# A change to a kernel

A Trainium2 kernel in Tile. Each change is traced through the code before it is run; then its result is given, and at the end why.

## The inputs

From the reference program:

~~~python
kernel_name = 'mk_sandwich_d1_jaxref_r4_4ece8e'
~~~

The reference program's inputs, by name, type and shape:

~~~text
L0_attn_x: float32 [16, 512, 256]
L0_attn_in_proj_w: float32 [1288, 256]
L0_attn_conv_w: float32 [768, 4]
L0_attn_conv_b: float32 [768]
L0_attn_dt_bias: float32 [8]
L0_attn_A_log: float32 [8]
L0_attn_D: float32 [8]
L0_attn_norm_w: float32 [512]
L0_attn_out_proj_w: float32 [256, 512]
L0_ffn_W1: float32 [1024, 256]
L0_ffn_b1: float32 [1024]
L0_ffn_W2: float32 [256, 1024]
L0_ffn_b2: float32 [256]
~~~

## The kernel

This version passes the check below.

~~~python
from contextlib import ExitStack
import concourse.bass as bass
import concourse.tile as tile
from concourse import mybir
from concourse.masks import make_identity
from concourse._compat import with_exitstack
F32 = mybir.dt.float32
BF16 = mybir.dt.bfloat16
AF = mybir.ActivationFunctionType
ALU = mybir.AluOpType
AX = mybir.AxisListType
PSUM = bass.MemoryType.PSUM
P = 128
L = 512
NC = L // P
DM = 256
DI = 512
NST = 128
NH = 8
HD = 64
CONV = DI + 2 * NST
NCV = CONV // P
DPROJ = 2 * DI + 2 * NST + NH
NJ = DI // P
FF = 1024
NF = FF // P
EPS = 1e-5
ATANH = [1.0 / k for k in (17, 15, 13, 11, 9, 7, 5, 3)]
@with_exitstack
def mamba_ffn_kernel(
    ctx: ExitStack,
    tc: tile.TileContext,
    x: bass.AP,
    w_in: bass.AP,
    conv_w: bass.AP,
    conv_b: bass.AP,
    dt_bias: bass.AP,
    a_log: bass.AP,
    d_skip: bass.AP,
    norm_w: bass.AP,
    w_out: bass.AP,
    w1: bass.AP,
    b1: bass.AP,
    w2: bass.AP,
    b2: bass.AP,
    out: bass.AP,
):
    nc = tc.nc
    NB = x.shape[0]
    const = ctx.enter_context(tc.tile_pool(name="const", bufs=1))
    io = ctx.enter_context(tc.tile_pool(name="io", bufs=3))
    sa = ctx.enter_context(tc.tile_pool(name="sa", bufs=2))
    three = ctx.enter_context(tc.tile_pool(name="three", bufs=3))
    one = ctx.enter_context(tc.tile_pool(name="one", bufs=1))
    big = ctx.enter_context(tc.tile_pool(name="big", bufs=4))
    sb = ctx.enter_context(tc.tile_pool(name="sb", bufs=2))
    small = ctx.enter_context(tc.tile_pool(name="small", bufs=3))
    dram = ctx.enter_context(tc.tile_pool(name="dram", bufs=2, space=bass.MemoryType.DRAM))
    ps_a = ctx.enter_context(tc.tile_pool(name="ps_a", bufs=4, space=PSUM))
    ps_tr = ctx.enter_context(tc.tile_pool(name="ps_tr", bufs=2, space=PSUM))
    ps_c = ctx.enter_context(tc.tile_pool(name="ps_c", bufs=2, space=PSUM))
    xin = {}
    def load_x(b):
        xt = io.tile([P, NC, DM], F32, tag="xin", name=f"xin_{b}")
        nc.sync.dma_start(xt, x[b].rearrange("(c p) d -> p c d", p=P))
        xin[b] = xt
    load_x(0)
    ident = const.tile([P, P], F32)
    make_identity(nc, ident)
    ones = const.tile([P, P], F32)
    nc.gpsimd.memset(ones, 1.0)
    incl = const.tile([P, P], F32)
    nc.gpsimd.affine_select(
        out=incl, in_=ones, compare_op=ALU.is_ge, fill=0.0, base=0,
        pattern=[[1, P]], channel_multiplier=-1,
    )
    after = const.tile([P, P], F32)
    nc.gpsimd.affine_select(
        out=after, in_=ones, compare_op=ALU.is_gt, fill=0.0, base=0,
        pattern=[[-1, P]], channel_multiplier=1,
    )
    rhs_e = const.tile([P, NC, NH, P], BF16)
    lhs_e = const.tile([P, NC, P], BF16)
    def exponent_constants():
        nc.gpsimd.affine_select(
            out=rhs_e[:, 0], in_=rhs_e[:, 0], compare_op=ALU.is_ge, fill=-1e30, base=126,
            pattern=[[0, NH], [1, P]], channel_multiplier=-2,
        )
        yield 1.0
        for j in range(3):
            nc.gpsimd.affine_select(
                out=rhs_e[:, 0], in_=rhs_e[:, 0], compare_op=ALU.not_equal, fill=-1.0, base=-j,
                pattern=[[-3, NH], [0, P]], channel_multiplier=1,
            )
            yield 1.0
        for j in range(2):
            nc.gpsimd.affine_select(
                out=lhs_e, in_=lhs_e, compare_op=ALU.not_equal, fill=1.0, base=126 - j,
                pattern=[[0, NC], [1, P]], channel_multiplier=-2,
            )
            yield 1.0
        nc.gpsimd.memset(lhs_e[0:27], 1.0)
        for c in range(1, NC):
            nc.scalar.copy(rhs_e[:, c], rhs_e[:, 0])
            yield 1.0
    mhalf = const.tile([P, NC], F32)
    nc.gpsimd.memset(mhalf, -0.5)
    win_sb = const.tile([P, 2, DI + CONV], F32)
    win_v = w_in.rearrange("(k p) n -> p k n", p=P)
    nc.sync.dma_start(win_sb[:, :, DI:], win_v[:, :, DI : DI + CONV])
    cw_sb = const.tile([P, NCV, 4], F32)
    nc.scalar.dma_start(cw_sb, conv_w)
    cb_sb = const.tile([P, NCV], F32)
    nc.scalar.dma_start(cb_sb, conv_b)
    nc.sync.dma_start(win_sb[:, :, 0:DI], win_v[:, :, 0:DI])
    wdt_sb = const.tile([P, 2, 32], F32)
    nc.gpsimd.memset(wdt_sb, 0.0)
    nc.sync.dma_start(wdt_sb[:, :, 0:NH], win_v[:, :, DI + CONV :])
    dtb = const.tile([P, 1], F32)
    nc.gpsimd.memset(dtb, 0.0)
    for b in range(1, min(3, NB)):
        load_x(b)
    alog = const.tile([P, NH], F32)
    nc.scalar.dma_start(alog, a_log.partition_broadcast(P))
    dsk = const.tile([P, NJ], F32)
    for q in range(2):
        nc.scalar.dma_start(
            dsk[q * HD : (q + 1) * HD, :],
            d_skip.rearrange("(j q) -> q j", q=2)[q].partition_broadcast(HD),
        )
    nw_sb = const.tile([P, DI // P], F32)
    nc.scalar.dma_start(nw_sb, norm_w)
    b1_sb = const.tile([P, NF], F32)
    nc.scalar.dma_start(b1_sb, b1)
    b2_sb = const.tile([P, DM], F32)
    nc.scalar.dma_start(b2_sb, b2.partition_broadcast(P))
    wo_sb = const.tile([P, DI // P, DM], F32)
    nc.sync.dma_start(wo_sb, w_out.rearrange("(k p) n -> p k n", p=P))
    w1_in = one.tile([P, NF, L], F32, tag="hT", name="w1_in")
    w1_sb = w1_in[:, 0 : 2 * FF // L, :].rearrange("p f t -> p (f t)").rearrange(
        "p (k n) -> p k n", k=2
    )
    nc.sync.dma_start(w1_sb, w1.rearrange("(k p) n -> p k n", p=P))
    w1_bf = const.tile([P, 2, FF], BF16)
    w2_sb = const.tile([P, NF, DM], F32)
    nc.sync.dma_start(w2_sb, w2.rearrange("(k p) n -> p k n", p=P))
    for c in range(NC):
        nc.sync.dma_start(dtb[32 * c : 32 * c + NH, :], dt_bias.rearrange("(h o) -> h o", o=1))
    negA = const.tile([P, NH], F32)
    nc.scalar.activation(negA, alog, AF.Exp)
    nc.vector.tensor_scalar_mul(negA, negA, -1.0)
    x3p_0 = one.tile([P, 3, 2, L], BF16, tag="x3p", name="low_2")
    ternaries = {
        1: (w1_sb, w1_in[:, 4:8, :].rearrange("p f t -> p (f t)"), w1_bf),
        2: (w2_sb, x3p_0.rearrange("p j k t -> p (j k t)")[:, 0 : 4 * L], w2_sb),
    }
    halves = {}
    def scales():
        for k in range(DI // P):
            nc.scalar.activation(
                wo_sb[:, k, :], wo_sb[:, k, :], AF.Copy, scale=nw_sb[:, k : k + 1]
            )
        for n, (w, low, _) in ternaries.items():
            part = small.tile([P, 1], F32, tag="tpart", name=f"tpart_{n}")
            nc.vector.tensor_reduce(part, w, AX.XY, ALU.add, apply_absolute_value=True)
            yield 2.0
            tot = ps_tr.tile([P, 512], F32, tag="tr", name=f"ttot_{n}")
            nc.tensor.matmul(tot[:, 0:1], ones, part, start=True, stop=True)
            half = const.tile([P, 1], F32, name=f"thalf_{n}")
            nc.vector.tensor_scalar(half, tot[:, 0:1], 1.0 / (DM * FF), 1e-8, ALU.mult, ALU.max)
            nc.vector.tensor_scalar_mul(half, half, 0.5)
            nhalf = const.tile([P, 1], F32, name=f"tnhalf_{n}")
            nc.vector.tensor_scalar_mul(nhalf, half, -1.0)
            flat = w.rearrange("p k n -> p (k n)")
            for j in range(4):
                at = slice(j * 512, (j + 1) * 512)
                nc.gpsimd.tensor_scalar(low[:, at], flat[:, at], nhalf, None, ALU.is_lt)
            halves[n] = half
            yield 1.0
    def ternary(n):
        w, low, dst = ternaries[n]
        flat, to = w.rearrange("p k n -> p (k n)"), dst.rearrange("p k n -> p (k n)")
        for j in range(4):
            at = slice(j * 512, (j + 1) * 512)
            nc.vector.scalar_tensor_tensor(
                to[:, at], flat[:, at], halves[n], low[:, at], ALU.is_gt, ALU.subtract
            )
            yield 1.0
    class Norm:
        def __init__(self, src, name):
            self.src = src
            self.st = small.tile([P, NC, 6], F32, tag="st", name=f"st_{name}")
            self.mv = small.tile([P, NC, 2], F32, tag="mv", name=f"mv_{name}")
            self.rs = small.tile([P, NC], F32, tag="rs", name=f"rs_{name}", bufs=4)
            self.off = small.tile([P, NC], F32, tag="off", name=f"off_{name}", bufs=6)
        def stats(self, *chunks):
            for c in chunks:
                nc.vector.bn_stats(self.st[:, c, :], self.src[:, c, :])
                nc.vector.bn_aggr(self.mv[:, c, :], self.st[:, c, :])
        def scale(self, lo, hi):
            rs = self.rs[:, lo:hi]
            nc.vector.tensor_scalar_add(rs, self.mv[:, lo:hi, 1], EPS)
            nc.gpsimd.tensor_tensor(rs, rs, mhalf[:, lo:hi], ALU.pow)
        def offset(self, lo, hi):
            nc.vector.tensor_scalar_mul(self.off[:, lo:hi], self.mv[:, lo:hi, 0], -1.0)
            self.scale(lo, hi)
            nc.gpsimd.tensor_tensor(
                self.off[:, lo:hi], self.off[:, lo:hi], self.rs[:, lo:hi], ALU.mult
            )
        def shift(self, lo, hi, more=None):
            self.scale(lo, hi)
            nc.gpsimd.tensor_tensor(
                self.off[:, lo:hi], self.mv[:, lo:hi, 0], self.rs[:, lo:hi], ALU.mult
            )
            if more is not None:
                nc.gpsimd.tensor_tensor(
                    self.off[:, lo:hi], self.off[:, lo:hi], more[:, lo:hi], ALU.add
                )
        def normal(self, dst, *chunks):
            for c in chunks:
                nc.scalar.activation(
                    dst[:, c, :], self.src[:, c, :], AF.Identity,
                    bias=self.off[:, c : c + 1], scale=self.rs[:, c : c + 1],
                )
        def apply(self, dst, *chunks):
            for c in chunks:
                nc.vector.tensor_scalar(
                    dst[:, c, :], self.src[:, c, :], self.rs[:, c : c + 1],
                    self.off[:, c : c + 1], ALU.mult, ALU.subtract,
                )
    def transposed(dst, src, name):
        for k in range(2):
            pt = ps_tr.tile([P, 512], F32, tag="tr", name=f"pt_{name}_{k}")
            for c in range(NC):
                nc.tensor.transpose(
                    pt[:, c * P : (c + 1) * P], src[:, c, k * P : (k + 1) * P], ident
                )
            nc.scalar.copy(dst[:, k, :], pt)
    def heads(t):
        return t.rearrange("p (h d) -> p h d", h=NH)
    def stage_a(b, kinds):
        x1, x1T = normed.pop(b)
        xbc = sa.tile([P, NCV, L], F32, tag="xbc", name=f"xbc_{b}")
        zs = three.tile([P, NJ, L], F32, tag="zs", name=f"zs_{b}")
        dt = sa.tile([P, NC, NH], F32, tag="dt", name=f"dt_{b}")
        seqs[b] = dict(x1=x1, dt=dt, xbc=xbc, zs=zs)
        late = []
        def block(m):
            pm = ps_a.tile([P, L], F32, tag="a", name=f"pm_{b}_{m}")
            for k in range(2):
                nc.tensor.matmul(
                    pm, win_sb[:, k, DI + m * P : DI + (m + 1) * P], x1T[:, k, :],
                    start=(k == 0), stop=(k == 1),
                )
            cv = sb.tile([P, L], F32, tag="cv", name=f"cv_{b}_{m}", bufs=3)
            nc.scalar.activation(cv, pm, AF.Copy, scale=cw_sb[:, m, 3:4])
            for j in range(1, 4):
                nc.vector.scalar_tensor_tensor(
                    cv[:, j:], pm[:, 0 : L - j], cw_sb[:, m, 3 - j : 4 - j], cv[:, j:],
                    ALU.mult, ALU.add,
                )
            while late:
                late.pop()()
            late.append(
                lambda: nc.scalar.activation(
                    xbc[:, m, :], cv, AF.Silu, bias=cb_sb[:, m : m + 1]
                )
            )
        def z_block(j):
            pz = ps_a.tile([P, L], F32, tag="a", name=f"pz_{b}_{j}")
            for k in range(2):
                nc.tensor.matmul(
                    pz, win_sb[:, k, j * P : (j + 1) * P], x1T[:, k, :],
                    start=(k == 0), stop=(k == 1),
                )
            nc.scalar.activation(zs[:, j, :], pz, AF.Silu)
        def dt_rows():
            pq = ps_a.tile([P, L], F32, tag="a", name=f"pq_{b}")
            for k in range(2):
                for c in range(NC):
                    nc.tensor.matmul(
                        pq[32 * c : 32 * (c + 1), 0:P], wdt_sb[:, k, :],
                        x1T[:, k, c * P : (c + 1) * P], start=(k == 0), stop=(k == 1),
                    )
            rows = small.tile([P, P], F32, tag="dtr", name=f"dtr_{b}", bufs=1)
            nc.scalar.activation(rows, pq[:, 0:P], AF.Identity, bias=dtb)
            return rows
        def dt_turned(rows):
            pq = ps_a.tile([P, L], F32, tag="a", name=f"pqt_{b}")
            nc.tensor.transpose(pq[:, 0:P], rows, ident)
            nc.vector.tensor_copy(
                dt, pq[:, 0:P].rearrange("p (c h) -> p c h", c=NC)[:, :, 0:NH]
            )
            neg = small.tile([P, NC * NH], F32, tag="sp_n", name=f"sp_n_{b}")
            df = dt.rearrange("p c h -> p (c h)")
            nc.vector.scalar_tensor_tensor(neg, df, -1.0, df, ALU.mult, ALU.min)
            nc.vector.tensor_scalar_min(neg, neg, -1e-7)
            seqs[b]["neg"] = neg
        blocks, zs_left = list(range(NCV)), list(range(NJ))
        for kind in kinds:
            if kind == "b":
                block(blocks.pop(0))
                yield 1.72
            elif kind == "z":
                z_block(zs_left.pop(0))
                yield 1.72
            elif kind == "d":
                rows = dt_rows()
                yield 0.6
            else:
                dt_turned(rows)
                yield 0.3
        seqs[b].update(late=late, block=block)
    def stage_a5(b):
        seqs[b].pop("block")(NCV - 1)
        yield 1.72
    def stage_a6(b):
        for act in seqs[b].pop("late"):
            act()
        yield 0.1
    def stage_a1(b):
        s = seqs[b]
        while s["late"]:
            s["late"].pop()()
        s["sil"] = small.tile([P, NC * NH], F32, tag="sp_s", name=f"sp_s_{b}")
        nc.scalar.activation(s["sil"], s["neg"], AF.Silu)
        yield 0.1
    def stage_a0(b):
        norm = Norm(xin[b], f"a{b}")
        norm.stats(0, 1)
        yield 0.2
        norm.stats(2, 3)
        norm.offset(0, NC)
        yield 0.4
        x1 = three.tile([P, NC, DM], F32, tag="x1", name=f"x1_{b}")
        norm.normal(x1, 0, 1, 2, 3)
        normed[b] = x1
        yield 0.4
    def stage_t0(b):
        x1 = normed[b]
        x1T = one.tile([P, 2, L], F32, tag="x1T", name=f"x1T_{b}")
        transposed(x1T, x1, f"a{b}")
        normed[b] = x1, x1T
        yield 0.9
    def stage_a2(b):
        W = NC * NH
        dt, neg, sil = seqs[b]["dt"], seqs[b].pop("neg"), seqs[b].pop("sil")
        df = dt.rearrange("p c h -> p (c h)")
        z = small.tile([P, W], F32, tag="sp_z", name=f"sp_z_{b}", bufs=1)
        nc.vector.scalar_tensor_tensor(z, neg, 2.0, sil, ALU.mult, ALU.subtract)
        nc.vector.reciprocal(z, z)
        nc.vector.tensor_mul(z, z, sil)
        e = small.tile([P, W], F32, tag="sp_e", name=f"sp_e_{b}", bufs=1)
        nc.vector.tensor_mul(e, z, z)
        yield 0.15
        acc = small.tile([P, W], F32, tag="sp_a", name=f"sp_a_{b}", bufs=1)
        nc.vector.tensor_scalar_mul(acc, e, ATANH[0])
        for k in ATANH[1:4]:
            nc.vector.scalar_tensor_tensor(acc, acc, k, e, ALU.add, ALU.mult)
        yield 0.15
        for k in ATANH[4:]:
            nc.vector.scalar_tensor_tensor(acc, acc, k, e, ALU.add, ALU.mult)
        yield 0.15
        nc.vector.scalar_tensor_tensor(acc, acc, 1.0, z, ALU.add, ALU.mult)
        nc.vector.tensor_scalar_max(df, df, 0.0)
        nc.vector.scalar_tensor_tensor(df, acc, 2.0, df, ALU.mult, ALU.add)
        a = small.tile([P, NC, NH], F32, tag="a", name=f"a_{b}")
        nc.vector.tensor_tensor(a, dt, negA.unsqueeze(1).to_broadcast([P, NC, NH]), ALU.mult)
        yield 0.25
        sums_of(b, a)
        yield 0.3
    def sums_of(b, a):
        W = NC * NH
        af = a.rearrange("p c h -> p (c h)")
        pd = ps_tr.tile([P, 512], F32, tag="tr", name=f"pd_{b}")
        for i, tri in enumerate((after, ones)):
            nc.tensor.matmul(pd[:, i * W : (i + 1) * W], tri, af, start=True, stop=True)
        nc.tensor.matmul(pd[0:W, 2 * W : 2 * W + P], af, incl, start=True, stop=True)
        sums = small.tile([P, 2, W], F32, tag="sums", name=f"sums_{b}")
        nc.vector.tensor_copy(sums.rearrange("p i w -> p (i w)"), pd[:, 0 : 2 * W])
        pc = pd[0:W, 2 * W : 2 * W + P]
        cum = small.tile([W, P], F32, tag="dtr", name=f"cum_{b}", bufs=1)
        nc.scalar.copy(cum, pc)
        cp = small.tile([W, 3, P], BF16, tag="cp", name=f"cp_{b}", bufs=1)
        rest = small.tile([W, P], F32, tag="cr", name=f"cr_{b}", bufs=1)
        nc.vector.tensor_copy(cp[:, 0, :], pc)
        nc.vector.tensor_sub(rest, pc, cp[:, 0, :])
        nc.vector.tensor_copy(cp[:, 1, :], rest)
        nc.vector.tensor_sub(cp[:, 2, :], rest, cp[:, 1, :])
        away = dram.tile([NC, NH, 3, P], BF16, tag="away", name=f"away_{b}")
        nc.sync.dma_start(away.rearrange("c h j t -> (c h) j t"), cp)
        nc.sync.dma_start(
            lhs_e[0:24], away.rearrange("c h j t -> (h j) c t")
        )
        nc.sync.dma_start(
            rhs_e[24:27].rearrange("j c h t -> j (c h) t"),
            away.rearrange("c h j t -> j (c h) t"),
        )
        seqs[b].update(sums=sums, cum=cum)
    def stage_b0(b):
        s = seqs[b]
        s["dec"] = small.tile([P, 2, NC, NH], F32, tag="dec", name=f"dec_{b}")
        nc.scalar.activation(
            s["dec"].rearrange("p i c h -> p (i c h)"), s["sums"].rearrange("p i w -> p (i w)"),
            AF.Exp,
        )
        cum = s.pop("cum")
        nc.scalar.activation(cum, cum, AF.Exp)
        s["way"] = dram.tile([NC * NH, P], F32, tag="way", name=f"way_{b}")
        nc.sync.dma_start(s["way"], cum)
        yield 0.1
    def stage_d(b):
        s = seqs[b]
        s["ct"] = one.tile([P, NC - 1, NH, P], F32, tag="ct", name=f"ct_{b}")
        nc.sync.dma_start(
            s["ct"].rearrange("p c h t -> p (c h t)"),
            s.pop("way")[NH:, :].rearrange("w t -> (w t)").partition_broadcast(P),
        )
        yield 0.1
    def stage_e(b):
        s = seqs[b]
        xbc, ct = s["xbc"], s["ct"]
        for c in range(1, NC):
            nc.gpsimd.tensor_tensor(
                ct[:, c - 1], ct[:, c - 1],
                xbc[:, 5, c * P : (c + 1) * P].unsqueeze(1).to_broadcast([P, NH, P]), ALU.mult,
            )
            yield 0.7 if c == 1 else 0.15
    def stage_b1(b, lo, hi):
        mts = seqs[b].setdefault("mts", [])
        for c in range(lo, hi):
            n = f"{b}_{c}"
            mt = big.tile([P, NH, P], F32, tag="mt", name=f"mt_{n}")
            for q in range(2):
                hs = slice(4 * q, 4 * q + 4)
                pe = ps_a.tile([P, 512], F32, tag="a", name=f"pe_{n}_{q}")
                nc.tensor.matmul(
                    pe, lhs_e[:, c, :], rhs_e[:, c, hs, :].rearrange("p h t -> p (h t)"),
                    start=True, stop=True,
                )
                nc.scalar.activation(mt[:, hs, :].rearrange("p h t -> p (h t)"), pe, AF.Exp)
                yield 0.25
            mts.append(mt)
    def stage_b2(b):
        s = seqs[b]
        dt, xbc, zs, dec, mts = s["dt"], s["xbc"], s["zs"], s["dec"], s["mts"]
        ct = s.pop("ct")
        def over_d(t):
            return t.unsqueeze(2).to_broadcast([P, NH, HD])
        s["rms"] = small.tile([P, NC], F32, tag="rms", name=f"rms_{b}")
        sq = small.tile([P, NC, P], F32, tag="sq", name=f"sq_{b}", bufs=1)
        def squares(c, y):
            nc.scalar.activation(y, zs[:, :, c * P : (c + 1) * P], AF.Square)
            nc.gpsimd.tensor_tensor(y[:, 0:2, :], y[:, 0:2, :], y[:, 2:4, :], ALU.add)
            nc.gpsimd.tensor_tensor(sq[:, c, :], y[:, 0, :], y[:, 1, :], ALU.add)
        def root(lo, hi):
            pss = ps_tr.tile([P, 512], F32, tag="tr", name=f"pss_{b}_{lo}")
            for c in range(lo, hi):
                nc.tensor.matmul(
                    pss[:, c : c + 1], sq[:, c, :], ones[:, 0:1], start=True, stop=True
                )
            rms = s["rms"][:, lo:hi]
            nc.vector.tensor_scalar(rms, pss[:, lo:hi], 1.0 / DI, EPS, ALU.mult, ALU.add)
            nc.gpsimd.tensor_tensor(rms, rms, mhalf[:, lo:hi], ALU.pow)
        def prepare(c):
            n = f"{b}_{c}"
            tok = slice(c * P, (c + 1) * P)
            px = ps_a.tile([P, 512], F32, tag="a", name=f"px_{n}")
            for m in range(4):
                nc.tensor.transpose(px[:, m * P : (m + 1) * P], xbc[:, m, tok], ident)
            xdt = sb.tile([P, DI], F32, tag="xdt", name=f"xdt_{n}")
            nc.vector.tensor_tensor(heads(xdt), heads(px), over_d(dt[:, c, :]), ALU.mult)
            pg = ps_tr.tile([P, 512], F32, tag="tr", name=f"pg_{n}")
            nc.tensor.matmul(pg[:, 0:P], xbc[:, 4, tok], xbc[:, 5, tok], start=True, stop=True)
            nc.tensor.transpose(pg[:, P : 2 * P], xbc[:, 4, tok], ident)
            cbt = pg[:, 0:P]
            nc.vector.tensor_tensor(cbt, cbt, incl, ALU.mult)
            bT = xend = None
            if c < NC - 1:
                bT = sb.tile([P, P], F32, tag="bT", name=f"bT_{n}")
                nc.vector.tensor_copy(bT, pg[:, P : 2 * P])
                xend = sb.tile([P, DI], F32, tag="xend", name=f"xend_{n}")
                nc.gpsimd.tensor_tensor(
                    heads(xend), heads(xdt), over_d(dec[:, 0, c, :]), ALU.mult
                )
            nc.vector.scalar_tensor_tensor(
                mts[c], mts[c], 1.0, cbt.unsqueeze(1).to_broadcast([P, NH, P]), ALU.min, ALU.mult
            )
            return xdt, bT, xend
        state = None
        ready = prepare(0)
        yield 0.8
        ready_1 = prepare(1)
        yield 0.8
        for c in range(NC):
            n = f"{b}_{c}"
            tok = slice(c * P, (c + 1) * P)
            xdt, bT, xend = ready
            if c < NC - 1:
                pst = ps_a.tile([P, DI], F32, tag="a", name=f"pst_{n}")
                nc.tensor.matmul(pst, bT, xend, start=True, stop=True)
                nstate = sb.tile([P, DI], F32, tag="state", name=f"state_{n}")
                if c == 0:
                    nc.scalar.copy(nstate, pst)
                else:
                    nc.gpsimd.tensor_tensor(
                        heads(nstate), heads(state), over_d(dec[:, 1, c, :]), ALU.mult
                    )
                    nc.vector.tensor_tensor(nstate, pst, nstate, ALU.add)
                yield 0.9
            py = ps_a.tile([P, NJ, P], F32, tag="a", name=f"py_{n}")
            for j in range(NJ):
                for h in (2 * j, 2 * j + 1):
                    nc.tensor.matmul(
                        py[h % 2 * HD : (h % 2 + 1) * HD, j, :], xdt[:, h * HD : (h + 1) * HD],
                        mts[c][:, h, :], start=True, stop=(c == 0),
                    )
                if c == 0:
                    continue
                for h in (2 * j, 2 * j + 1):
                    nc.tensor.matmul(
                        py[h % 2 * HD : (h % 2 + 1) * HD, j, :], state[:, h * HD : (h + 1) * HD],
                        ct[:, c - 1, h, :], start=False, stop=True,
                    )
            y = sb.tile([P, NJ, P], F32, tag="yt", name=f"y_{n}")
            for j in range(NJ):
                nc.vector.scalar_tensor_tensor(
                    y[:, j, :], xbc[:, j, tok], dsk[:, j : j + 1], py[:, j, :],
                    ALU.mult, ALU.add,
                )
            nc.gpsimd.tensor_tensor(zs[:, :, tok], y, zs[:, :, tok], ALU.mult)
            yield 1.1 if c == 0 else 2.2
            ready = ready_1
            if c + 2 < NC:
                ready_1 = prepare(c + 2)
                yield 0.8
            if c < NC - 1:
                squares(c, y)
                state = nstate
        yield 1.4
        root(0, NC - 1)
        s.update(squares=lambda: squares(NC - 1, y), root=lambda: root(NC - 1, NC))
    def stage_c1(b):
        s = seqs[b]
        g, x1 = s["zs"], s["x1"]
        att = one.tile([P, NC, DM], F32, tag="att", name=f"att_{b}")
        s.pop("squares")()
        rms = s["rms"]
        last = b == NB - 1
        if last:
            x2 = io.tile([P, NC, DM], F32, tag="xin", name=f"x2_{b}")
            rests = io.tile([P, NC, DM], F32, tag="xin", name=f"rests_{b}")
            rests = rests.rearrange("p c d -> p (c d)").rearrange("p (k t) -> p k t", k=2)
        else:
            x2 = one.tile([P, NC, DM], F32, tag="x2", name=f"x2_{b}")
        x3 = one.tile([P, NC, DM], F32, tag="att", name=f"x3_{b}")
        norm_c, norm_f = Norm(att, f"c{b}"), Norm(x2, f"f{b}")
        def second_stream(lo, hi):
            for c in range(lo, hi):
                nc.vector.scalar_tensor_tensor(
                    x2[:, c, :], att[:, c, :], norm_c.rs[:, c : c + 1], xin[b][:, c, :],
                    ALU.mult, ALU.add,
                )
                norm_f.stats(c)
            norm_f.offset(lo, hi)
        yield 0.05
        for c in range(NC):
            if last:
                po = ps_a.tile([P, L], F32, tag="a", name=f"po_{b}_{c}")
            else:
                po = ps_c.tile([P, L], F32, tag="c", name=f"po_{b}_{c}")
            for k in range(NJ):
                nc.tensor.matmul(
                    po[:, 0:DM], g[:, k, c * P : (c + 1) * P], wo_sb[:, k, :],
                    start=(k == 0), stop=(k == NJ - 1),
                )
            if c == 2:
                s.pop("root")()
            nc.vector.scalar_tensor_tensor(
                att[:, c, :], po[:, 0:DM], rms[:, c : c + 1], x1[:, c, :], ALU.mult, ALU.add
            )
            norm_c.stats(c)
            if c % 2 == 1:
                norm_c.shift(c - 1, c + 1)
            if c == 3:
                second_stream(0, 2)
                second_stream(2, 4)
                if b + 3 < NB:
                    load_x(b + 3)
            yield (0.1, 0.07, 0.01, 0.33)[c]
        norm_f.normal(x3, 0, 1, 2, 3)
        yield 0.22
        if not last:
            rests = one.tile([P, 2, L], F32, tag="o", name=f"rests_{b}")
        x3p = one.tile([P, 3, 2, L], BF16, tag="x3p", name=f"x3p_{b}")
        for k in range(2):
            pt = ps_tr.tile([P, 512], F32, tag="tr", name=f"pt_f{b}_{k}")
            for c in range(NC):
                nc.tensor.transpose(
                    pt[:, c * P : (c + 1) * P], x3[:, c, k * P : (k + 1) * P], ident
                )
            nc.scalar.copy(x3p[:, 0, k, :], pt)
            nc.vector.tensor_sub(rests[:, k, :], pt, x3p[:, 0, k, :])
        yield 0.12
        for k in range(2):
            nc.scalar.copy(x3p[:, 1, k, :], rests[:, k, :])
            nc.gpsimd.tensor_sub(x3p[:, 2, k, :], rests[:, k, :], x3p[:, 1, k, :])
        s.update(x2=x2, x3p=x3p, shift=norm_c.off)
    def stage_c2(b):
        s = seqs.pop(b)
        x2, x3p, shift = s["x2"], s["x3p"], s["shift"]
        hT = one.tile([P, NF, L], F32, tag="hT", name=f"hT_{b}")
        def passes(ph, f, lo, hi):
            for j in range(lo, hi):
                for k in range(2):
                    nc.tensor.matmul(
                        ph, w1_bf[:, k, f * P : (f + 1) * P], x3p[:, j, k, :],
                        start=(j == 0 and k == 0), stop=(j == 2 and k == 1),
                    )
        def bent(ph, f):
            nc.scalar.activation(hT[:, f, :], ph, AF.Gelu, bias=b1_sb[:, f : f + 1])
        phs = [ps_c.tile([P, L], F32, tag="c", name=f"ph_{b}_{f}") for f in range(2)]
        for f in range(2):
            passes(phs[f], f, 0, 2)
            yield 0.86
        for f in range(2):
            passes(phs[f], f, 2, 3)
            bent(phs[f], f)
            yield 0.44
        for f in range(2, NF):
            ph = ps_c.tile([P, L], F32, tag="c", name=f"ph_{b}_{f}")
            passes(ph, f, 0, 3)
            bent(ph, f)
            yield 1.3
        o = one.tile([P, NC, DM], F32, tag="o", name=f"o_{b}")
        norm_o = Norm(o, f"o{b}")
        def finish(lo, hi):
            norm_o.apply(o, *range(lo, hi))
            nc.gpsimd.tensor_tensor(o[:, lo:hi], o[:, lo:hi], x2[:, lo:hi], ALU.add)
            nc.sync.dma_start(
                out[b].rearrange("(c p) d -> p c d", p=P)[:, lo:hi], o[:, lo:hi]
            )
        for c in range(NC):
            pf = ps_c.tile([P, L], F32, tag="c", name=f"pf_{b}_{c}")
            for f in range(NF):
                nc.tensor.matmul(
                    pf[:, 0:DM], hT[:, f, c * P : (c + 1) * P], w2_sb[:, f, :],
                    start=(f == 0), stop=(f == NF - 1),
                )
                if f % 2 == 1 and f < NF - 1:
                    yield 0.86
            nc.vector.tensor_tensor(o[:, c, :], pf[:, 0:DM], b2_sb, ALU.add)
            norm_o.stats(c)
            if b == NB - 1:
                norm_o.shift(c, c + 1, shift)
                finish(c, c + 1)
                yield 0.86
                continue
            if c % 2 == 1:
                norm_o.shift(c - 1, c + 1, shift)
            if c == 2:
                finish(0, 2)
            yield 0.86
        if b < NB - 1:
            endings.append(lambda: finish(2, 4))
    def chain(*stages):
        for st in stages:
            yield from st
    def interleave(*streams):
        live = [[g, w, lo, hi, 0.0] for g, w, lo, hi in streams]
        while live:
            at = [lo + (hi - lo) * done / w for _, w, lo, hi, done in live]
            i = at.index(min(at))
            step = next(live[i][0], None)
            if step is None:
                live.pop(i)
            else:
                live[i][4] += step
    def ending():
        while endings:
            endings.pop()()
        yield 0.1
    seqs = {}
    normed = {}
    endings = []
    E_WORK = 1.0
    A0_WORK, T0_WORK, A_WORK, A2_WORK, B1_WORK, B2_WORK = 1.0, 0.9, 18.1, 1.0, 0.5, 14.9
    C1_WORK, C2_WORK = 1.0, 24.2
    EVEN, BESIDE = "bzbdzbtzbzbb", "bbdtzbzbzbz"
    ordered = {
        mybir.EngineType.PE, mybir.EngineType.Activation, mybir.EngineType.Pool,
        mybir.EngineType.DVE,
    }
    def run(stage):
        for _ in stage:
            pass
    with tc.manual_schedule(engines=ordered):
        nc.vector.memset(rhs_e[:, 0], 0.0)
        nc.vector.memset(lhs_e, 0.0)
        interleave(
            (
                chain(stage_a0(0), stage_t0(0), stage_a(0, EVEN)),
                A0_WORK + T0_WORK + A_WORK, 0.0, 1.0,
            ),
            (exponent_constants(), 9.0, 0.15, 0.9),
            (stage_a0(1), A0_WORK, 0.4, 0.9),
        )
        run(stage_t0(1))
        run(stage_a1(0))
        interleave(
            (stage_a2(0), A2_WORK, 0.0, 0.6),
            (scales(), 6.0, 0.35, 0.9),
            (stage_a(1, EVEN), A_WORK, 0.0, 1.0),
        )
        run(stage_a1(1))
        run(stage_b0(0))
        run(stage_d(0))
        for i in range(NB - 1):
            if i > 0:
                interleave(
                    (ending(), 0.1, 0.0, 0.01),
                    *([(ternary(2), 4.0, 0.1, 0.7)] if i == 1 else []),
                    *([(stage_a6(i), 0.1, 0.02, 0.03)] if i > 1 else []),
                    (stage_a(i + 1, BESIDE), A_WORK - 1.72, 0.0, 1.0),
                    (stage_c1(i - 1), C1_WORK, 0.0, 1.0),
                    (stage_e(i), E_WORK, 0.06, 1.0),
                )
                run(stage_a1(i + 1))
            second = [
                (stage_b0(i + 1), 0.1, 0.5, 0.51),
                (stage_b1(i + 1, 0, 2), 2 * B1_WORK, 0.68, 0.8),
                (stage_b1(i + 1, 2, 3), B1_WORK, 0.86, 0.9),
                (stage_b1(i + 1, 3, 4), B1_WORK, 0.95, 0.99),
            ]
            if i > 0:
                second.append((stage_c2(i - 1), C2_WORK, 0.02, 1.0))
                second.append((stage_b2(i), B2_WORK, 0.0, 0.98))
                second.append((stage_a2(i + 1), A2_WORK, 0.15, 0.5))
                second.append((stage_a5(i + 1), 1.7, 0.58, 0.66))
            else:
                second.append((stage_b1(0, 0, NC), 4 * B1_WORK, 0.0, 0.1))
                second.append((stage_e(0), E_WORK, 0.0, 0.3))
                second.append((stage_b2(0), B2_WORK, 0.04, 0.98))
                second.append((stage_a2(1), A2_WORK, 0.03, 0.5))
                second.append((ternary(1), 4.0, 0.3, 0.7))
            second.append((stage_d(i + 1), 0.1, 0.92, 0.93))
            if i + 2 < NB:
                second.append((stage_a0(i + 2), A0_WORK, 0.6, 0.9))
                second.append((stage_t0(i + 2), T0_WORK, 0.94, 0.97))
            interleave(*second)
        run(stage_a6(NB - 1))
        interleave(
            (ending(), 0.1, 0.05, 0.06),
            (stage_e(NB - 1), E_WORK, 0.0, 0.25),
            (stage_c1(NB - 2), C1_WORK, 0.0, 0.4),
            (stage_b2(NB - 1), B2_WORK, 0.0, 0.53),
            (stage_c2(NB - 2), C2_WORK, 0.4, 0.98),
            (stage_c1(NB - 1), C1_WORK, 0.54, 1.0),
        )
        interleave((ending(), 0.1, 0.05, 0.06), (stage_c2(NB - 1), C2_WORK, 0.0, 1.0))
def kernel(
    L0_attn_x, L0_attn_in_proj_w, L0_attn_conv_w, L0_attn_conv_b, L0_attn_dt_bias, L0_attn_A_log,
    L0_attn_D, L0_attn_norm_w, L0_attn_out_proj_w, L0_ffn_W1, L0_ffn_b1, L0_ffn_W2, L0_ffn_b2,
):
    import numpy as np
    import concourse.bacc as bacc
    from concourse.bass_utils import run_bass_kernel_spmd
    def columns(v):
        return np.asarray(v).reshape(-1, P).T
    laid_out = {
        "x": L0_attn_x,
        "w_in": np.asarray(L0_attn_in_proj_w).T,
        "conv_w": np.asarray(L0_attn_conv_w).reshape(NCV, P, 4).transpose(1, 0, 2),
        "conv_b": columns(L0_attn_conv_b),
        "dt_bias": L0_attn_dt_bias,
        "a_log": L0_attn_A_log,
        "d_skip": L0_attn_D,
        "norm_w": columns(L0_attn_norm_w),
        "w_out": np.asarray(L0_attn_out_proj_w).T,
        "w1": np.asarray(L0_ffn_W1).T,
        "b1": columns(L0_ffn_b1),
        "w2": np.asarray(L0_ffn_W2).T,
        "b2": L0_ffn_b2,
    }
    nc = bacc.Bacc("TRN2", target_bir_lowering=False, num_devices=1)
    arrays, args = {}, []
    for name, v in laid_out.items():
        v = np.ascontiguousarray(v)
        arrays[f"in_{name}"] = v
        args.append(
            nc.dram_tensor(f"in_{name}", v.shape, mybir.dt.from_np(v.dtype), kind="ExternalInput").ap()
        )
    shape = arrays["in_x"].shape
    args.append(nc.dram_tensor("out_0", shape, F32, kind="ExternalOutput").ap())
    with tile.TileContext(nc) as tc:
        mamba_ffn_kernel(tc, *args)
    r = run_bass_kernel_spmd(nc, [arrays], core_ids=[0])
    return r.results[0]["out_0"]
~~~

## The check

Each version is built for the chip and then run in the instruction-level simulator with its race detector on. The run must end, and the outputs must be finite and agree with the reference within bounds. A version can fail by a data race, a semaphore race, a deadlock, NaN or inf, wrong values, a read of memory that it has not written, or a refusal by the build. The simulator fills memory that was never written with NaN and refuses most reads of bytes that still belong to an earlier tile. Tile gives a tile its slot at its first write; tiles of one tag take their slots in the order in which the code first writes them, while other ready work may be reordered; a deadlock over slots is found when the kernel is built.

## Change 1, to the kernel above

~~~diff
--- before.py
+++ after.py
@@ -116,10 +116,10 @@
     wdt_sb = const.tile([P, 2, 32], F32)
     nc.gpsimd.memset(wdt_sb, 0.0)
     nc.sync.dma_start(wdt_sb[:, :, 0:NH], win_v[:, :, DI + CONV :])
-    dtb = const.tile([P, 1], F32)
-    nc.gpsimd.memset(dtb, 0.0)
     for b in range(1, min(3, NB)):
         load_x(b)
+    dtb = const.tile([P, NH], F32)
+    nc.scalar.dma_start(dtb, dt_bias.partition_broadcast(P))
     alog = const.tile([P, NH], F32)
     nc.scalar.dma_start(alog, a_log.partition_broadcast(P))
     dsk = const.tile([P, NJ], F32)
@@ -144,8 +144,6 @@
     w1_bf = const.tile([P, 2, FF], BF16)
     w2_sb = const.tile([P, NF, DM], F32)
     nc.sync.dma_start(w2_sb, w2.rearrange("(k p) n -> p k n", p=P))
-    for c in range(NC):
-        nc.sync.dma_start(dtb[32 * c : 32 * c + NH, :], dt_bias.rearrange("(h o) -> h o", o=1))
     negA = const.tile([P, NH], F32)
     nc.scalar.activation(negA, alog, AF.Exp)
     nc.vector.tensor_scalar_mul(negA, negA, -1.0)
@@ -162,7 +160,8 @@
             )
         for n, (w, low, _) in ternaries.items():
             part = small.tile([P, 1], F32, tag="tpart", name=f"tpart_{n}")
-            nc.vector.tensor_reduce(part, w, AX.XY, ALU.add, apply_absolute_value=True)
+            flat = w.rearrange("p k n -> p (k n)")
+            nc.scalar.activation(low, flat, AF.Abs, accum_out=part)
             yield 2.0
             tot = ps_tr.tile([P, 512], F32, tag="tr", name=f"ttot_{n}")
             nc.tensor.matmul(tot[:, 0:1], ones, part, start=True, stop=True)
@@ -171,7 +170,6 @@
             nc.vector.tensor_scalar_mul(half, half, 0.5)
             nhalf = const.tile([P, 1], F32, name=f"tnhalf_{n}")
             nc.vector.tensor_scalar_mul(nhalf, half, -1.0)
-            flat = w.rearrange("p k n -> p (k n)")
             for j in range(4):
                 at = slice(j * 512, (j + 1) * 512)
                 nc.gpsimd.tensor_scalar(low[:, at], flat[:, at], nhalf, None, ALU.is_lt)
@@ -283,15 +281,16 @@
                         x1T[:, k, c * P : (c + 1) * P], start=(k == 0), stop=(k == 1),
                     )
             rows = small.tile([P, P], F32, tag="dtr", name=f"dtr_{b}", bufs=1)
-            nc.scalar.activation(rows, pq[:, 0:P], AF.Identity, bias=dtb)
+            nc.scalar.copy(rows, pq[:, 0:P])
             return rows
         def dt_turned(rows):
             pq = ps_a.tile([P, L], F32, tag="a", name=f"pqt_{b}")
             nc.tensor.transpose(pq[:, 0:P], rows, ident)
-            nc.vector.tensor_copy(
-                dt, pq[:, 0:P].rearrange("p (c h) -> p c h", c=NC)[:, :, 0:NH]
-            )
-            neg = small.tile([P, NC * NH], F32, tag="sp_n", name=f"sp_n_{b}")
+            nc.vector.tensor_tensor(
+                dt, pq[:, 0:P].rearrange("p (c h) -> p c h", c=NC)[:, :, 0:NH],
+                dtb.unsqueeze(1).to_broadcast([P, NC, NH]), ALU.add,
+            )
+            neg = small.tile([P, NC * NH], F32, tag="sp_n", name=f"sp_n_{b}", bufs=2)
             df = dt.rearrange("p c h -> p (c h)")
             nc.vector.scalar_tensor_tensor(neg, df, -1.0, df, ALU.mult, ALU.min)
             nc.vector.tensor_scalar_min(neg, neg, -1e-7)
@@ -319,10 +318,13 @@
             act()
         yield 0.1
     def stage_a1(b):
+        late = seqs[b]["late"]
+        while late:
+            late.pop()()
+        yield from stage_sil(b)
+    def stage_sil(b):
         s = seqs[b]
-        while s["late"]:
-            s["late"].pop()()
-        s["sil"] = small.tile([P, NC * NH], F32, tag="sp_s", name=f"sp_s_{b}")
+        s["sil"] = small.tile([P, NC * NH], F32, tag="sp_s", name=f"sp_s_{b}", bufs=1)
         nc.scalar.activation(s["sil"], s["neg"], AF.Silu)
         yield 0.1
     def stage_a0(b):
@@ -379,7 +381,7 @@
         sums = small.tile([P, 2, W], F32, tag="sums", name=f"sums_{b}")
         nc.vector.tensor_copy(sums.rearrange("p i w -> p (i w)"), pd[:, 0 : 2 * W])
         pc = pd[0:W, 2 * W : 2 * W + P]
-        cum = small.tile([W, P], F32, tag="dtr", name=f"cum_{b}", bufs=1)
+        cum = small.tile([W, P], F32, tag="cum", name=f"cum_{b}", bufs=1)
         nc.scalar.copy(cum, pc)
         cp = small.tile([W, 3, P], BF16, tag="cp", name=f"cp_{b}", bufs=1)
         rest = small.tile([W, P], F32, tag="cr", name=f"cr_{b}", bufs=1)
@@ -444,7 +446,7 @@
     def stage_b2(b):
         s = seqs[b]
         dt, xbc, zs, dec, mts = s["dt"], s["xbc"], s["zs"], s["dec"], s["mts"]
-        ct = s.pop("ct")
+        ct = s["ct"]
         def over_d(t):
             return t.unsqueeze(2).to_broadcast([P, NH, HD])
         s["rms"] = small.tile([P, NC], F32, tag="rms", name=f"rms_{b}")
@@ -686,7 +688,7 @@
     E_WORK = 1.0
     A0_WORK, T0_WORK, A_WORK, A2_WORK, B1_WORK, B2_WORK = 1.0, 0.9, 18.1, 1.0, 0.5, 14.9
     C1_WORK, C2_WORK = 1.0, 24.2
-    EVEN, BESIDE = "bzbdzbtzbzbb", "bbdtzbzbzbz"
+    FIRST, SECOND, BESIDE = "bdbtbzbzbzbz", "bdbtzbzbzbzb", "bbdtzbzbzbz"
     ordered = {
         mybir.EngineType.PE, mybir.EngineType.Activation, mybir.EngineType.Pool,
         mybir.EngineType.DVE,
@@ -699,50 +701,53 @@
         nc.vector.memset(lhs_e, 0.0)
         interleave(
             (
-                chain(stage_a0(0), stage_t0(0), stage_a(0, EVEN)),
+                chain(stage_a0(0), stage_t0(0), stage_a(0, FIRST)),
                 A0_WORK + T0_WORK + A_WORK, 0.0, 1.0,
             ),
-            (exponent_constants(), 9.0, 0.15, 0.9),
-            (stage_a0(1), A0_WORK, 0.4, 0.9),
+            (exponent_constants(), 9.0, 0.1, 0.5),
+            (stage_a0(1), A0_WORK, 0.096, 0.5),
+            (chain(stage_sil(0), stage_a2(0)), 0.1 + A2_WORK, 0.42, 0.85),
         )
         run(stage_t0(1))
-        run(stage_a1(0))
+        run(stage_a6(0))
         interleave(
-            (stage_a2(0), A2_WORK, 0.0, 0.6),
-            (scales(), 6.0, 0.35, 0.9),
-            (stage_a(1, EVEN), A_WORK, 0.0, 1.0),
-        )
-        run(stage_a1(1))
-        run(stage_b0(0))
-        run(stage_d(0))
-        for i in range(NB - 1):
-            if i > 0:
-                interleave(
-                    (ending(), 0.1, 0.0, 0.01),
-                    *([(ternary(2), 4.0, 0.1, 0.7)] if i == 1 else []),
-                    *([(stage_a6(i), 0.1, 0.02, 0.03)] if i > 1 else []),
-                    (stage_a(i + 1, BESIDE), A_WORK - 1.72, 0.0, 1.0),
-                    (stage_c1(i - 1), C1_WORK, 0.0, 1.0),
-                    (stage_e(i), E_WORK, 0.06, 1.0),
-                )
-                run(stage_a1(i + 1))
+            (stage_a(1, SECOND), A_WORK, 0.0, 0.8),
+            (stage_b0(0), 0.1, 0.1, 0.11),
+            (stage_d(0), 0.1, 0.11, 0.12),
+            (stage_b1(0, 0, NC), 4 * B1_WORK, 0.12, 0.1201),
+            (stage_b2(0), B2_WORK, 0.2, 0.9),
+            (stage_e(0), E_WORK, 0.22, 0.65),
+            (scales(), 6.0, 0.3, 0.6),
+            (chain(stage_sil(1), stage_a2(1)), 0.1 + A2_WORK, 0.3, 0.75),
+            (stage_a0(2), A0_WORK, 0.6, 0.85),
+            (ternary(1), 4.0, 0.75, 0.95),
+            (stage_a6(1), 0.1, 0.86, 0.861),
+            (stage_b0(1), 0.1, 0.88, 0.881),
+            (stage_b1(1, 0, 2), 2 * B1_WORK, 0.89, 0.9),
+            (stage_b1(1, 2, 4), 2 * B1_WORK, 0.94, 0.98),
+            (stage_d(1), 0.1, 0.95, 0.96),
+            (stage_t0(2), T0_WORK, 0.96, 1.0),
+        )
+        for i in range(1, NB - 1):
+            interleave(
+                (ending(), 0.1, 0.0, 0.01),
+                *([(ternary(2), 4.0, 0.1, 0.7)] if i == 1 else []),
+                *([(stage_a6(i), 0.1, 0.02, 0.03)] if i > 1 else []),
+                (stage_a(i + 1, BESIDE), A_WORK - 1.72, 0.0, 1.0),
+                (stage_c1(i - 1), C1_WORK, 0.0, 1.0),
+                (stage_e(i), E_WORK, 0.06, 1.0),
+            )
+            run(stage_a1(i + 1))
             second = [
                 (stage_b0(i + 1), 0.1, 0.5, 0.51),
                 (stage_b1(i + 1, 0, 2), 2 * B1_WORK, 0.68, 0.8),
                 (stage_b1(i + 1, 2, 3), B1_WORK, 0.86, 0.9),
                 (stage_b1(i + 1, 3, 4), B1_WORK, 0.95, 0.99),
             ]
-            if i > 0:
-                second.append((stage_c2(i - 1), C2_WORK, 0.02, 1.0))
-                second.append((stage_b2(i), B2_WORK, 0.0, 0.98))
-                second.append((stage_a2(i + 1), A2_WORK, 0.15, 0.5))
-                second.append((stage_a5(i + 1), 1.7, 0.58, 0.66))
-            else:
-                second.append((stage_b1(0, 0, NC), 4 * B1_WORK, 0.0, 0.1))
-                second.append((stage_e(0), E_WORK, 0.0, 0.3))
-                second.append((stage_b2(0), B2_WORK, 0.04, 0.98))
-                second.append((stage_a2(1), A2_WORK, 0.03, 0.5))
-                second.append((ternary(1), 4.0, 0.3, 0.7))
+            second.append((stage_c2(i - 1), C2_WORK, 0.02, 1.0))
+            second.append((stage_b2(i), B2_WORK, 0.0, 0.98))
+            second.append((stage_a2(i + 1), A2_WORK, 0.15, 0.5))
+            second.append((stage_a5(i + 1), 1.7, 0.58, 0.66))
             second.append((stage_d(i + 1), 0.1, 0.92, 0.93))
             if i + 2 < NB:
                 second.append((stage_a0(i + 2), A0_WORK, 0.6, 0.9))
~~~

### Trace

1. The hunks in order.
 - `dtb`: from `[P, 1]`, memset plus four row DMAs, to `[P, NH]`, one broadcast DMA on the scalar queue. The row DMAs go.
 - `scales`: the Vector absolute reduce becomes `nc.scalar.activation(low, flat, AF.Abs, accum_out=part)`; `flat` moves up.
 - `dt_rows`: plain copy. `dt_turned`: adds `dtb` on Vector. `sp_n` drops from 3 slots to 2.
 - `stage_a1` splits into a flush and `stage_sil`; `sp_s` drops from 3 slots to 1.
 - `cum` moves from tag `dtr` to its own tag.
 - `stage_b2`: `ct` is read, not popped.
 - Orders `FIRST`, `SECOND`; the first two interleaves are rebuilt; the loop starts at 1.

2. Bias. Before, partition `32*c + h` of `rows` received `dt_bias[h]`, then the transpose moved it to column `32*c + h`. Now columns `(c, 0:NH)` of the transposed bank are added to `dtb` broadcast over c, shape `[P, 4, 8]` on all sides. The values are the same. Each partition of `dtb` is filled by the DMA, in the form `a_log` uses. The add has one PSUM input and one SBUF input, which Vector may take. The transpose reads 128 rows, and all of `pq[:, 0:P]` is written because `wdt_sb` is 32 wide with zeros.

3. Abs with accumulator. Case n=1: `flat` is 2*1024 = 2048 fp32, `low` is `w1_in[:, 4:8]`, 4*512 = 2048, disjoint from `w1_sb` (rows 0 to 3). Case n=2: `low` is 2048 of the 3072 bf16 elements of `x3p_0`. Could the bf16 output spoil the sum? The Trainium skill's page on ScalarE activation tables says the accumulator output adds the fp32 results, and `part` is fp32. The Abs bytes in `low` are scratch, overwritten by `is_lt` before `ternary` reads them; both writes touch the same tile, so they are ordered. Summation order may shift the threshold by rounding only. ScalarE accepts these SBUF operands.

4. First interleave. The main stream has weight 20. a0 and t0 take 1.9, then b 3.62, d 4.22, b 5.94, t 6.24, so `neg` exists by 0.312. `stage_sil(0)` starts at 0.42. `FIRST` holds six b and four z, plus d and t: 17.2 + 0.9 = 18.1.
 Does `sums_of(0)` send its DMAs into `lhs_e`/`rhs_e` before the constants are finished? It comes after 0.1 + 0.7 of 1.1: 0.42 + 0.43*0.727 = 0.733. The constants yield 9 units and end at 0.5, the `memset(lhs_e[0:27])` included. The DMAs are later in code, on the same tiles, so the rows survive.

5. Late activation of block 5. `stage_sil(0)` does not flush. `run(stage_a6(0))` follows, after `seqs[b].update(late=...)` has run at the end of `stage_a`. `stage_a6(1)` at 0.86 follows `stage_a(1)`, which ends at 0.8. In the loop, `a6(i)` is skipped for i = 1, so no second pop of `late` occurs. For b = 2 the old path holds: a1 flushes, a5 appends to the same list, a6 pops.

6. Second interleave, producers of sequence 0. b0 at 0.1 sets `dec` and `way`; d at 0.11 takes `way` and sets `ct`; b1 at 0.12 yields 8*0.25 = 2.0 and sets four `mts`; b2 begins at 0.2. All the keys exist. `stage_e(0)` begins at 0.22, after b2 took `ct`; the key remains because it is no longer popped.

7. Is each `ct` chunk multiplied by C before `py` reads it? b2 positions are 0.2 + 0.7*w/14.9. `py` c=1 is at w 5.3: 0.449; c=2 at 9.2: 0.632; c=3 at 11.4: 0.736. `stage_e` multiplies chunk 1 at 0.22, chunk 2 at 0.22 + 0.43*0.7 = 0.521, chunk 3 at 0.22 + 0.43*0.85 = 0.586. Each multiply is first. `xbc[:, 5]` of sequence 0 was written by `a6(0)`.

8. Single-slot tags, where a late reader could deadlock the ordered engines.
 - `ct_1` at 0.95: the last `ct_0` read is at 0.736.
 - `mt_1_0` at 0.89, `mt_1_2` at 0.94: all four old `mt` tiles are last read by 0.736.
 - `x1T_2` at 0.96: `stage_a(1)` ended at 0.8. `x1T_1`: after the whole first interleave.
 - `cum_1` at 0.3 + 0.45*0.8/1.1 = 0.627: `b0(0)` read `cum_0` at 0.1. `cum_2` comes in trip 1; `b0(1)` ran at 0.88.
 - `rows_1`: `rows_0` was read at its own t step.
 - `sil_1` at 0.3: `sil_0` was consumed in the first interleave. `sil_2`: `a2(1)` finished by 0.75.
 - `neg` with two slots: `neg_2` needs `neg_0`, which is finished.
 - hT: `w1_in` is last read by `ternary(1)`, ending at 0.95, before `hT_0` in trip 1.
 The slots close without a cycle.

9. `neg_1` is made at 0.8*4.04/18.1 = 0.179, before sil(1) at 0.3. `lhs_e` is overwritten at 0.627, after b1(0) at 0.12 and before b1(1) at 0.89. `halves[1]` is set near 0.4, `ternary(1)` starts at 0.75. `a0(2)` finishes by 0.85, before t0(2) at 0.96. It needs `xin[2]`, hence NB of at least 3; NB is `x.shape[0]`, which the input list gives as 16.

10. PSUM: 4+2+2 = 8 banks. Each `ps_a` or `ps_tr` tile in the new interleaves (pt, pm, pz, pq, pe, px, pg, pst, py, pd, tot, pss) is evacuated in the step that fills it, so no bank is held across a yield there.

11. SBUF bytes per partition, small tiles rounded to 32: const 39648; io 12288; sa 24832; three 36864; one 16384+6144+4096+12288+3*4096 = 51200; big 16384; sb 6144+4096+1024+4096+4096+4096 = 23552; small 96+288+96+128+192+512+256+128+384+384+768+512+768+512+768+96+2048 = 7936. The total is 212704 against about 212,800 (about 208 KiB), leaving about 100. The change is `cum` +512, `sp_s` -256, `sp_n` -128: +128. It fits, narrowly; any small reservation not in the printed lines could matter.

12. Loop trips i ≥ 1 keep the former branch. Trip 1 finds `ct_1` and all `mts`; the last trip and tail are unchanged.

13. Weighing: no ordering, slot or value fault was found. The riskiest new access is `py` reading `ct` while `stage_e` is interleaved with b2; the multiplies at 0.22, 0.521 and 0.586 precede reads at 0.449, 0.632 and 0.736. The remaining risks are the narrow SBUF margin and the builder's view of Abs with an accumulator into bf16. The forecast is a pass.

Verdict before the run: it passes the check (chance of passing: 83 in 100).

### Result

The version passed the check.

## Why change 1 passed

A near version deadlocked:

~~~text
DeadlockException: Deadlock detected!
Tile xin_3_924 (needed by I-925, InstDMACopy from kernel.py::65) is waiting for a slot of tag 'xin' of pool 'io' (bufs=3); all of that tag's slots are held by xin_0_90, xin_1_117, xin_2_119.
Tile dtr_1_389 (needed by I-390, InstTensorCopy from kernel.py::284) is waiting for a slot of tag 'dtr' of pool 'small' (bufs=1); all of that tag's slots are held by cum_0_326.
Tile pe_0_1_0_415 (needed by I-416, InstMatmult from kernel.py::439) is waiting for a slot of tag 'a' of pool 'ps_a' (bufs=4); all of that tag's slots are held by pe_0_0_0_408, pe_0_0_1_411, pm_1_1_396, pq_1_380.
[cut]
~~~

From that version to this one:

~~~diff
--- before.py
+++ after.py
@@ -291,5 +291,5 @@
                 dtb.unsqueeze(1).to_broadcast([P, NC, NH]), ALU.add,
             )
-            neg = small.tile([P, NC * NH], F32, tag="sp_n", name=f"sp_n_{b}")
+            neg = small.tile([P, NC * NH], F32, tag="sp_n", name=f"sp_n_{b}", bufs=2)
             df = dt.rearrange("p c h -> p (c h)")
             nc.vector.scalar_tensor_tensor(neg, df, -1.0, df, ALU.mult, ALU.min)
@@ -325,5 +325,5 @@
     def stage_sil(b):
         s = seqs[b]
-        s["sil"] = small.tile([P, NC * NH], F32, tag="sp_s", name=f"sp_s_{b}")
+        s["sil"] = small.tile([P, NC * NH], F32, tag="sp_s", name=f"sp_s_{b}", bufs=1)
         nc.scalar.activation(s["sil"], s["neg"], AF.Silu)
         yield 0.1
@@ -382,5 +382,5 @@
         nc.vector.tensor_copy(sums.rearrange("p i w -> p (i w)"), pd[:, 0 : 2 * W])
         pc = pd[0:W, 2 * W : 2 * W + P]
-        cum = small.tile([W, P], F32, tag="dtr", name=f"cum_{b}", bufs=1)
+        cum = small.tile([W, P], F32, tag="cum", name=f"cum_{b}", bufs=1)
         nc.scalar.copy(cum, pc)
         cp = small.tile([W, 3, P], BF16, tag="cp", name=f"cp_{b}", bufs=1)
~~~

The easiest place to break is the single-slot tag `dtr`. In the second interleave `rows_1` is written at 0.8\*1.72/18.1 = 0.076, because `SECOND` begins "bd". `stage_b0(0)`, which reads `cum_0`, starts only at 0.1. `tag="cum"` keeps it right: `rows_1` then needs only the slot of `rows_0`, read by its transpose in the first interleave.

In the near version `cum_0` still used `tag="dtr"`, `bufs=1`, and was written at 0.733 of the first interleave. The message shows `dtr_1_389` waiting on `cum_0_326`. The copy into `rows_1` sits on the ordered Activation queue ahead of the Exp of `cum_0`, so the slot can never be released. The waits of `pe_0_1_0_415` and `xin_3_924` are likely consequences.

The starting kernel shared the tag too. There `rows_1` came at 5.16/18.1 = 0.285 and `cum_0` at 0.6\*0.7 = 0.42, so no `rows` tile was written between `cum_0` and its reader `run(stage_b0(0))`. The copy into `cum_0` did have to wait for the transpose of `rows_1`, issued later at 9.2/18.1 = 0.508, but that read is on the Tensor queue and needed nothing behind the copy.

The deciding rule is in the code, the message and the stated rule for Tile: a slot is taken at first write, in code order, and ordered engines cannot bring a later reader forward.

On a chip. No chip run of this version is shown, and a pass in the simulator leaves that open.

The trace in hindsight. The forecast was right. Step 8 decided it: it tested `cum_1` and `rows_1` as separate single-slot tags and put the read of `cum_0` at 0.1. It did not ask what the old shared tag would do with `rows_1` at 0.076, and step 13 ranked `ct` as the riskiest access instead. The recount confirms 212704 bytes, the positions 0.449, 0.632 and 0.736, and the `cum_1` position 0.627. The pass settles, for build and simulator, the doubts about the narrow SBUF margin and Abs with an accumulator into bf16. Step 9 rested on NB, which the input list gives as 16.

To carry over. When stages on ordered engines are reinterleaved, list the first writes and last reads of every single-slot tag shared by different tiles, and check that each last read is issued before the next tile's first write, or at least that neither the read nor anything it needs stands behind that write on an ordered engine.
